# A change to a kernel

A Trainium2 kernel in Tile for eight cores. Each change is traced through the code before it is run; then its result is given, and at the end why.

## The reference

~~~python
import numpy as np
import jax
import jax.numpy as jnp
def _softmax(x, axis=-1):
    return jax.nn.softmax(x, axis=axis)
def _gelu(x):
    return jax.nn.gelu(x, approximate=True)
def _silu(x):
    return jax.nn.silu(x)
def _sigmoid(x):
    return jax.nn.sigmoid(x)
def _layernorm(x, axis=-1, eps=1e-05):
    m = jnp.mean(x, axis=axis, keepdims=True)
    v = jnp.var(x, axis=axis, keepdims=True)
    return (x - m) / jnp.sqrt(v + eps)
def _scatter_add(tgt, idx, src, axis=0):
    return tgt.at[idx].add(src)
def _segment_sum(src, seg, n):
    return jax.ops.segment_sum(src, seg, n)
kernel_name = 'mk_recurrent_d1_jaxref_r8_7c90e2'
def setup_float32(seed: int=0):
    np.random.seed(seed)
    _w = jnp.asarray
    def _L0_attn_setup():
        import jax, jax.numpy as jnp
        import numpy as np
        D_MODEL = 256
        NUM_HEADS = 16
        HEAD_DIM = D_MODEL // NUM_HEADS
        SCALE = HEAD_DIM ** (-0.5)
        ALPHA = 1.0
        key = jax.random.key(0)
        ks = jax.random.split(key, 9)
        B, T = (2, 256)
        s = 0.02
        w = lambda k: jax.random.normal(k, (D_MODEL, D_MODEL), jnp.float32) * s
        b = lambda k: jax.random.normal(k, (D_MODEL,), jnp.float32) * s
        return {'x': jax.random.normal(ks[0], (B, T, D_MODEL), jnp.float32), 'q_w': w(ks[1]), 'q_b': b(ks[2]), 'k_w': w(ks[3]), 'k_b': b(ks[4]), 'v_w': w(ks[5]), 'v_b': b(ks[6]), 'o_w': w(ks[7]), 'o_b': b(ks[8])}
    _L0_attn_in = _L0_attn_setup()
    def _L0_ffn_setup():
        import jax, jax.numpy as jnp
        import numpy as np
        NUM_EXPERTS = 8
        HIDDEN = 256
        INTER = 256
        TOP_K = 2
        key = jax.random.key(0)
        ks = jax.random.split(key, 7)
        hidden_states = jax.random.normal(ks[0], (4, 256, HIDDEN), dtype=jnp.float32)
        gate_w = jax.random.normal(ks[1], (HIDDEN, NUM_EXPERTS), dtype=jnp.float32) * 0.02
        fc1_w = jax.random.normal(ks[2], (NUM_EXPERTS, HIDDEN, INTER), dtype=jnp.float32) * 0.02
        fc1_b = jnp.zeros((NUM_EXPERTS, INTER), dtype=jnp.float32)
        fc2_w = jax.random.normal(ks[3], (NUM_EXPERTS, INTER, HIDDEN), dtype=jnp.float32) * 0.02
        fc2_b = jnp.zeros((NUM_EXPERTS, HIDDEN), dtype=jnp.float32)
        alpha = jax.random.normal(ks[4], (NUM_EXPERTS,), dtype=jnp.float32)
        return {'hidden_states': hidden_states, 'gate_w': gate_w, 'fc1_w': fc1_w, 'fc1_b': fc1_b, 'fc2_w': fc2_w, 'fc2_b': fc2_b, 'alpha': alpha}
    _L0_ffn_in = _L0_ffn_setup()
    _d = {'L0_attn_x': _L0_attn_in['x'], 'L0_attn_q_w': _L0_attn_in['q_w'], 'L0_attn_q_b': _L0_attn_in['q_b'], 'L0_attn_k_w': _L0_attn_in['k_w'], 'L0_attn_k_b': _L0_attn_in['k_b'], 'L0_attn_v_w': _L0_attn_in['v_w'], 'L0_attn_v_b': _L0_attn_in['v_b'], 'L0_attn_o_w': _L0_attn_in['o_w'], 'L0_attn_o_b': _L0_attn_in['o_b'], 'L0_ffn_gate_w': _L0_ffn_in['gate_w'], 'L0_ffn_fc1_w': _L0_ffn_in['fc1_w'], 'L0_ffn_fc1_b': _L0_ffn_in['fc1_b'], 'L0_ffn_fc2_w': _L0_ffn_in['fc2_w'], 'L0_ffn_fc2_b': _L0_ffn_in['fc2_b'], 'L0_ffn_alpha': _L0_ffn_in['alpha']}
    _x0 = _d['L0_attn_x']
    _d['L0_attn_x'] = jax.random.normal(jax.random.fold_in(jax.random.key(0), 1), (4, 1024, 256), dtype=_x0.dtype)
    del _x0
    return _d
def reference_float32(L0_attn_x, L0_attn_q_w, L0_attn_q_b, L0_attn_k_w, L0_attn_k_b, L0_attn_v_w, L0_attn_v_b, L0_attn_o_w, L0_attn_o_b, L0_ffn_gate_w, L0_ffn_fc1_w, L0_ffn_fc1_b, L0_ffn_fc2_w, L0_ffn_fc2_b, L0_ffn_alpha):
    def _L0_attn_ref(x, q_w, q_b, k_w, k_b, v_w, v_b, o_w, o_b):
        import jax, jax.numpy as jnp
        import numpy as np
        D_MODEL = 256
        NUM_HEADS = 16
        HEAD_DIM = D_MODEL // NUM_HEADS
        SCALE = HEAD_DIM ** (-0.5)
        ALPHA = 1.0
        B, T, D = x.shape
        H, HD = (NUM_HEADS, HEAD_DIM)
        def proj_split(w, bias):
            y = x @ w.T + bias
            return y.reshape(B, T, H, HD).transpose(0, 2, 1, 3).reshape(B * H, T, HD)
        Q = proj_split(q_w, q_b)
        K = proj_split(k_w, k_b)
        V = proj_split(v_w, v_b)
        S = jnp.einsum('hid,hjd->hij', K, Q) * SCALE
        idx = jnp.arange(T)
        delta = idx[:, None] - idx[None, :]
        decay = jnp.where(delta < 0, 0.0, -delta.astype(jnp.float32) ** ALPHA)
        S = jnp.where(delta < 0, -jnp.inf, S) + decay
        C = jax.nn.softmax(S, axis=-1)
        attn = jnp.einsum('hij,hjd->hid', C, V)
        attn = attn.reshape(B, H, T, HD).transpose(0, 2, 1, 3).reshape(B, T, D)
        return attn @ o_w.T + o_b
    def _L0_ffn_ref(hidden_states, gate_w, fc1_w, fc1_b, fc2_w, fc2_b, alpha):
        import jax, jax.numpy as jnp
        import numpy as np
        NUM_EXPERTS = 8
        HIDDEN = 256
        INTER = 256
        TOP_K = 2
        B, S, H = hidden_states.shape
        x = hidden_states.reshape(-1, H)
        probs = jax.nn.softmax(x @ gate_w, axis=-1)
        gate_score, gate_idx = jax.lax.top_k(probs, TOP_K)
        gate_score = gate_score / jnp.sum(gate_score, axis=-1, keepdims=True)
        onehot = jax.nn.one_hot(gate_idx, NUM_EXPERTS, dtype=x.dtype)
        combine = jnp.einsum('tk,tke->te', gate_score, onehot) * alpha[None, :]
        h = jnp.einsum('th,ehi->eti', x, fc1_w) + fc1_b[:, None, :]
        h = jax.nn.gelu(h, approximate=False)
        y = jnp.einsum('eti,eih->eth', h, fc2_w) + fc2_b[:, None, :]
        out = jnp.einsum('eth,te->th', y, combine)
        return out.reshape(B, S, H)
    x = L0_attn_x
    xn = _layernorm(x, axis=-1)
    s = _L0_attn_ref(xn, L0_attn_q_w, L0_attn_q_b, L0_attn_k_w, L0_attn_k_b, L0_attn_v_w, L0_attn_v_b, L0_attn_o_w, L0_attn_o_b)
    g = _silu(_L0_ffn_ref(xn, L0_ffn_gate_w, L0_ffn_fc1_w, L0_ffn_fc1_b, L0_ffn_fc2_w, L0_ffn_fc2_b, L0_ffn_alpha))
    x = x + s * g
    return x
_drawn_inputs = setup_float32
def setup_float32(seed=0):
    import zlib
    import numpy as np
    out = dict(_drawn_inputs(seed))
    spreads = {'L0_ffn_fc1_b': (0.0, 0.8), 'L0_ffn_fc2_b': (0.0, 0.8)}
    factors = {'L0_attn_q_w': 8.0,
     'L0_attn_q_b': 8.0,
     'L0_attn_k_w': 8.0,
     'L0_attn_k_b': 8.0,
     'L0_attn_v_w': 8.0,
     'L0_attn_v_b': 8.0,
     'L0_attn_o_w': 8.0,
     'L0_attn_o_b': 8.0,
     'L0_ffn_gate_w': 8.0,
     'L0_ffn_fc1_w': 8.0,
     'L0_ffn_fc2_w': 8.0,
     'L0_ffn_alpha': 8.0}
    for name, (base, spread) in spreads.items():
        noise = np.random.default_rng([zlib.crc32(name.encode()), seed]).standard_normal(out[name].shape)
        drawn = base * np.exp(spread * noise) if base else spread * noise
        out[name] = jnp.asarray(drawn.astype(out[name].dtype))
    for name, factor in factors.items():
        out[name] = (out[name] * factor).astype(out[name].dtype)
    return out
def setup_inputs():
    return {k: jnp.asarray(v).astype(jnp.bfloat16) for k, v in setup_float32(0).items()}
def reference(**inputs):
    out = reference_float32(**{k: v.astype(jnp.float32) for k, v in inputs.items()})
    return jax.tree.map(lambda v: v.astype(jnp.bfloat16), out)
~~~

## The kernel

This version passes the check below. Parts that the changes do not touch are left out, as marked.

~~~python
from contextlib import ExitStack
import concourse.bass as bass
from concourse import mybir
F32 = mybir.dt.float32
BF16 = mybir.dt.bfloat16
U32 = mybir.dt.uint32
ACTF = mybir.ActivationFunctionType
ALU = mybir.AluOpType
ENG = mybir.EngineType
AX = mybir.AxisListType
SHIFT = 25.0
HI = 75.0
LO = 68.0
EPS = 1e-5
def input_shard_spec():
    return {"L0_attn_x": (("core_a", "core_b"), None, None)}
def kernel(tc, ins, outs):
    nc = tc.nc
    out = outs[0]
    x = ins["L0_attn_x"]
    with ExitStack() as st:
        st.enter_context(nc.allow_low_precision(reason="bf16 operands, fp32 accumulation"))
        st.enter_context(nc.allow_non_contiguous_dma(reason="small bias loads"))
        sb = st.enter_context(tc.sbuf_pool(name="sb", bufs=1))
# ... lines 25 to 27 left out
        big = st.enter_context(tc.psum_pool(name="big", bufs=3))
        sm = st.enter_context(tc.psum_pool(name="sm", bufs=1))
        dram = st.enter_context(tc.tile_pool(name="dr", bufs=1, space=bass.MemoryType.DRAM))
        st.enter_context(tc.manual_schedule(
            engines={ENG.PE, ENG.Activation, ENG.DVE, ENG.Pool, ENG.SP}))
        xr = x[0].rearrange("(j p) d -> p j d", p=128)
        xa = sb.tile([128, 8, 256], BF16, name="xa")
        wnat = {n: sb.tile([128, 2, 256], BF16, name=f"w{n}n") for n in "qkvo"}
        qraw = sb.tile([1, 4, 4, 16], BF16, name="qraw")
        kraw = sb.tile([1, 4, 4, 16], BF16, name="kraw")
        vcol = sb.tile([128, 2], BF16, name="vcol")
        obraw = sb.tile([1, 256], BF16, name="obraw")
        qA = sb.tile([128, 4, 4, 32], BF16, name="qA")
        kA = sb.tile([128, 4, 4, 32], BF16, name="kA")
        qR = sb.tile([128, 128], BF16, name="qR")
        kR = sb.tile([128, 128], BF16, name="kR")
        gwt = sb.tile([128, 2, 8], BF16, name="gwt")
        f1 = sb.tile([128, 8, 2, 256], BF16, name="f1")
        f2 = sb.tile([128, 8, 2, 256], BF16, name="f2")
        fb1 = sb.tile([128, 8, 2], BF16, name="fb1")
        alp = sb.tile([128, 8], BF16, name="alp")
        def load_x(eng, t):
            js = slice(2 * t, 2 * t + 2)
            eng.dma_start(out=xa[:, js, :], in_=xr[:, js, :])
        def load_w(eng, n):
            eng.dma_start(
                out=wnat[n][:],
                in_=ins[f"L0_attn_{n}_w"][:, :].rearrange("(c p) d -> p c d", p=128),
            )
        def load_f(eng, t_, n, e):
            eng.dma_start(
                out=t_[:, e : e + 4],
                in_=ins[f"L0_ffn_{n}_w"][e : e + 4].rearrange("e (c p) i -> p e c i", p=128),
            )
        epst = sb.tile([128, 1], F32, name="epst")
        nc.vector.memset(epst[:], EPS)
        dum = sb.tile([128, 1], F32, name="dum")
# ... lines 65 to 81 left out
        def iota(ap, pat, base=0, cm=0):
            nc.gpsimd.iota(ap, pat, base=base, channel_multiplier=cm,
                           allow_small_or_imprecise_dtypes=True)
        pidx = sb.tile([128, 1], F32, name="pidx")
        idc = sb.tile([128, 128], F32, name="idc")
        jlo = sb.tile([128, 128], F32, name="jlo")
        irow = sb.tile([33, 128], F32, name="irow")
        thr = sb.tile([128, 1], F32, name="thr")
        par = sb.tile([128, 8], F32, name="par")
        hsrc = sb.tile([128, 2], F32, name="hsrc")
        wqT = sb.tile([128, 2, 16, 32], BF16, name="wqT")
        wkT = sb.tile([128, 2, 16, 32], BF16, name="wkT")
        VA = sb.tile([128, 8, 16, 32], BF16, name="VA")
        ones = sb.tile([128, 128], BF16, name="ones")
        cmb = sb.tile([128, 4, 32], BF16, name="cmb")
        cT = sb.tile([128, 4, 128], BF16, name="cT")
        fb2 = sb.tile([128, 256], BF16, name="fb2")
        obr = sb.tile([128, 256], BF16, name="obr")
        ident = sb.tile([128, 128], BF16, name="ident")
        hv = sb.tile([128, 1], F32, name="hv")
        perm = sb.tile([128, 128], BF16, name="perm")
        mA = sb.tile([128, 128], BF16, name="mA")
        eye = sb.tile([128, 2, 128], BF16, name="eye")
        r64 = sb.tile([128, 2], F32, name="r64")
        iota(pidx[:], [[0, 1]], cm=1)
        iota(idc[:], [[1, 128]])
        iota(jlo[:, 0:64], [[2, 64]])
        iota(jlo[:, 64:128], [[2, 64]], base=1)
# ... lines 110 to 112 left out
        warmt = sb.tile([128, 512], BF16, name="warmt")
# ... lines 114 to 125 left out
        nc.vector.memset(kA[32:33, :, :, 0:1], -1.0)
        nc.vector.tensor_scalar(out=ident[:], in0=idc[:], scalar1=pidx[:], scalar2=None,
                                op0=ALU.is_equal)
        iota(irow[:], [[2, 128]])
# ... lines 130 to 134 left out
        for g in range(2):
            iota(r64[64 * g : 64 * g + 64, :], [[64, 2]], cm=1)
        iota(par[:], [[1, 8]])
        nc.gpsimd.memset(ones[:], 1.0)
# ... lines 139 to 142 left out
        every = sb.tile([128, 4, 8, 256], BF16, name="every")
# ... lines 144 to 148 left out
        xo = sb.tile([128, 4, 256], BF16, name="xo")
        xor = x[0].rearrange("(t p h) d -> h p t d", t=4, p=128, h=2)
        nc.sync.dma_start(out=xo[:], in_=xor[bass.ds(h, 1)][0])
        load_f(nc.sync, f1, "fc1", 0)
        nc.sync.dma_start(out=vcol[:], in_=ins["L0_attn_v_b"][:].rearrange("(c p) -> p c", p=128))
        nc.sync.dma_start(out=obraw[:], in_=ins["L0_attn_o_b"][:].partition_broadcast(1))
        nc.sync.dma_start(
            out=fb1[:], in_=ins["L0_ffn_fc1_b"][:, :].rearrange("e (c p) -> p e c", p=128)
        )
        load_f(nc.sync, f1, "fc1", 4)
        nc.sync.dma_start(out=alp[:], in_=ins["L0_ffn_alpha"][:].partition_broadcast(128))
        load_w(nc.sync, "o")
        nc.sync.dma_start(out=fb2[0:8, :], in_=ins["L0_ffn_fc2_b"][:, :])
        load_f(nc.sync, f2, "fc2", 0)
        load_f(nc.sync, f2, "fc2", 4)
        def c_perm():
            nc.vector.tensor_copy(out=hv[:], in_=hsrc[:, bass.ds(h, 1)])
            nc.vector.tensor_scalar(out=jlo[:, 0:64], in0=jlo[:, 0:64], scalar1=hv[:],
                                    scalar2=None, op0=ALU.add)
            nc.vector.tensor_scalar(out=jlo[:, 64:128], in0=jlo[:, 64:128], scalar1=hv[:],
                                    scalar2=None, op0=ALU.subtract)
            nc.vector.tensor_scalar(out=perm[:], in0=jlo[:], scalar1=pidx[:], scalar2=None,
                                    op0=ALU.is_equal)
        def c_rows():
            nc.vector.tensor_copy(out=qR[32:33, :], in_=jlo[32:33, :])
            nc.vector.tensor_scalar(out=kR[32:33, :], in0=irow[32:33, :], scalar1=hv[32:33, :],
                                    scalar2=None, op0=ALU.add)
            nc.vector.tensor_copy(out=qA[0:1, :, :, 1:17], in_=qraw[:])
            nc.vector.tensor_scalar(out=kA[0:1, :, :, 1:17], in0=kraw[:], scalar1=0.25,
                                    scalar2=None, op0=ALU.mult)
        def mask_consts():
            for b in range(2):
                nc.vector.tensor_scalar(out=eye[:, b, :], in0=idc[:], scalar1=r64[:, b : b + 1],
                                        scalar2=None, op0=ALU.is_equal)
            th2 = sb.tile([128, 1], F32, name="th2")
            nc.vector.tensor_scalar(out=th2[:], in0=r64[:, 0:1], scalar1=2.0, scalar2=hv[:],
                                    op0=ALU.mult, op1=ALU.add)
            nc.vector.tensor_scalar(out=mA[:], in0=jlo[:], scalar1=th2[:], scalar2=-1.0e30,
                                    op0=ALU.is_gt, op1=ALU.mult)
        sel = sb.tile([128, 2, 32], BF16, name="sel")
        inv = sb.tile([128, 4, 2, 8], F32, name="inv")
        lov = sb.tile([128, 4, 2], F32, name="lov")
        mN = sb.tile([128, 2, 128], BF16, name="mN")
        mpad = sb.tile([128, 4, 4, 32], BF16, name="mpad")
        gm = sb.tile([128, 4, 8], F32, name="gm")
        mx0 = sb.tile([128, 2, 4, 4], F32, name="mx0")
        mx11 = sb.tile([128, 2], F32, name="mx11")
        gsqs = {}
        def guard_memsets():
            nc.gpsimd.memset(sel[:], 0.0)
            for g in range(4):
                nc.gpsimd.memset(sel[32 * g : 32 * g + 32, 0, g : g + 1], 1.0)
            nc.gpsimd.memset(inv[:], 0.0)
            for i in range(2, 8):
                for J in range(i + 1):
                    if (i, J) != (2, 1):
                        lim = HI + SHIFT + max(0, 128 * (i - J) - 127)
                        nc.gpsimd.memset(inv[:, i // 2, i % 2, J : J + 1], 1.0 / (lim * lim))
            nc.gpsimd.memset(lov[:, 0], 0.0)
            nc.gpsimd.memset(lov[:, 1:4], 1.0 / (LO - SHIFT))
            nc.gpsimd.memset(mpad[:], 0.0)
        def guard_consts():
            d1 = sb.tile([128, 2], F32, name="gd1")
            nc.vector.tensor_scalar(out=d1[:, 0:1], in0=thr[:], scalar1=4.0, scalar2=None,
                                    op0=ALU.is_ge)
            nc.vector.tensor_scalar(out=d1[:, 1:2], in0=thr[:], scalar1=64.0, scalar2=d1[:, 0:1],
                                    op0=ALU.is_le, op1=ALU.mult)
            nc.vector.tensor_scalar(out=sel[:, 0], in0=sel[:, 0], scalar1=d1[:, 1:2], scalar2=None,
                                    op0=ALU.mult)
            nc.vector.tensor_scalar(out=sel[:, 1], in0=sel[:, 0], scalar1=-1.0, scalar2=None,
                                    op0=ALU.mult)
        def guard_sq(t):
            gsq = gsqs[t] = sb.tile([128, 4, 512], BF16, name=f"gsq{t}")
            js = slice(2 * t, 2 * t + 2)
            q = QT[:, :, js, :].rearrange("p t j c -> p t (j c)")
            nc.gpsimd.tensor_tensor(out=gsq[:, :, 0:256], in0=q, in1=q, op=ALU.mult)
            e = nc.vector if t >= 2 else nc.gpsimd
            e.tensor_tensor(out=gsq[:, :, 256:384], in0=KT[t][:], in1=KT[t][:], op=ALU.mult)
            for j in range(2):
                e.tensor_tensor(
                    out=gsq[:, :, 384 + 64 * j : 448 + 64 * j], in0=QT[:, :, 2 * t + j, 0:64],
                    in1=KT[t][:, :, 64 * j : 64 * j + 64], op=ALU.mult)
        def guard_pe(t):
            tag = "oacc" if t == 2 else "mm"
            gp = sm.tile([128, 4, 128], F32, name=tag, tag=tag)
            for s_, a, b in ((0, 0, 3), (1, 3, 4)):
                for T in range(4):
                    nc.tensor.matmul(
                        out=gp[32 * T : 32 * T + 32, a:b, :], lhsT=sel[:, s_, :],
                        rhs=gsqs[t][:, T, 128 * a : 128 * b], start=s_ == 0, stop=True,
                        tile_position=(0, 32 * T), skip_group_check=True)
            nc.vector.tensor_reduce(out=gm[:, t, :], in_=gp[:].rearrange("p a (b c) -> p (a b) c", b=2), axis=AX.X,
                                    op=ALU.max)
        def guard_flag():
            cs = sb.tile([128, 74], F32, name="cs")
            q2 = sb.tile([128, 4, 2], F32, name="q2")
            c4 = cs[:, 0:64].rearrange("p (t b j) -> p t b j", t=4, b=2)
            bc = [128, 4, 2, 8]
            nc.vector.tensor_reduce(out=q2[:], in_=gm[:, :, 0:4].rearrange("p t (j b) -> p t j b", b=2),
                                    axis=AX.X, op=ALU.max)
            nc.vector.tensor_tensor(out=cs[:, 64:72].rearrange("p (t b) -> p t b", b=2),
                                    in0=gm[:, :, 6:8], in1=lov[:], op=ALU.mult)
            nc.vector.tensor_tensor(
                out=c4, in0=gm[:, :, 4:6].unsqueeze(3).to_broadcast(bc),
                in1=q2[:].rearrange("p t j -> p (t j)").unsqueeze(1).unsqueeze(1).to_broadcast(bc),
                op=ALU.mult)
            nc.vector.tensor_tensor(out=cs[:, 73:74], in0=mx11[:, 0:1], in1=mx11[:, 1:2], op=ALU.max)
            nc.vector.tensor_tensor(out=c4, in0=c4, in1=inv[:], op=ALU.mult)
            nc.vector.tensor_scalar(out=cs[:, 73:74], in0=cs[:, 73:74], scalar1=HI + 128.0,
                                    scalar2=None, op0=ALU.is_gt)
            nc.vector.tensor_reduce(out=cs[:, 72:73], in_=cs[:, 0:72], axis=AX.X, op=ALU.max)
            vio = sb.tile([128, 1], BF16, name="vio")
            nc.vector.tensor_scalar(out=vio[:], in0=cs[:, 72:73], scalar1=1.0,
                                    scalar2=cs[:, 73:74], op0=ALU.is_gt, op1=ALU.add)
            fp = sm.tile([1, 1], F32, name="mm", tag="mm")
            nc.tensor.matmul(out=fp[:], lhsT=vio[:], rhs=ones[:, 0:1], start=True, stop=True)
            f = sb.tile([1, 1], U32, name="flag")
            nc.vector.tensor_scalar(out=f[:], in0=fp[:], scalar1=1.0, scalar2=None, op0=ALU.min)
            return f
        def max_half(t, J, gp, mx):
            s_ = big.tile([128, 2, 512], F32, name="big", tag="big")
            for T in range(4):
                for g2 in range(2):
                    g = 2 * gp + g2
                    nc.tensor.matmul(
                        out=s_[:, g2, 128 * T : 128 * T + 128],
                        lhsT=KT[t][32 * g : 32 * g + 32, T, :],
                        rhs=QT[32 * g : 32 * g + 32, T, J, :], start=T == 0,
                        stop=T == 3 and J < 2 * t, tile_position=(32 * g, 0),
                        skip_group_check=True)
            if J >= 2 * t:
                for g2 in range(2):
                    r = slice(64 * g2, 64 * g2 + 64)
                    nc.tensor.matmul(
                        out=s_[:, g2, :].rearrange("p (t c) -> p t c", t=4),
                        lhsT=eye[r, J - 2 * t, :],
                        rhs=mA[r, :].unsqueeze(1).to_broadcast([64, 4, 128]),
                        start=False, stop=True, tile_position=(64 * g2, 0), skip_group_check=True)
            nc.vector.tensor_reduce(
                out=mx[:, J, 2 * gp : 2 * gp + 2, :],
                in_=s_[:].rearrange("p g (t c) -> p g t c", t=4), axis=AX.X, op=ALU.max)
        def pair_max(gp):
            s_ = big.tile([128, 2, 512], F32, name="big", tag="big")
            for T in range(4):
                for g2 in range(2):
                    g = 2 * gp + g2
                    nc.tensor.matmul(
                        out=s_[:, g2, 64 * T : 64 * T + 64],
                        lhsT=QT[32 * g : 32 * g + 32, T, 1, :],
                        rhs=KT[1][32 * g : 32 * g + 32, T, 0:64], start=T == 0, stop=T == 3,
                        tile_position=(32 * g, 0), skip_group_check=True)
            nc.vector.tensor_reduce(out=mx11[:, gp : gp + 1], in_=s_[:, :, 0:256], axis=AX.XY,
                                    op=ALU.max)
        def max_apply(t, mx, kp):
            m = mx[:, 0]
            if t:
                nc.vector.tensor_scalar(out=m, in0=m, scalar1=-256.0 * t, scalar2=None, op0=ALU.add)
            for J in range(1, 2 * t + 2):
                r = slice(64 if J == 2 * t + 1 else 0, 128)
                nc.vector.scalar_tensor_tensor(
                    out=mx[r, 0], in0=mx[r, J], scalar=128.0 * J - 256.0 * t, in1=mx[r, 0],
                    op0=ALU.add, op1=ALU.max)
            nc.vector.tensor_scalar(out=mpad[:, :, :, 18].rearrange("p t g -> p g t"), in0=m,
                                    scalar1=-1.0, scalar2=None, op0=ALU.mult)
            for T in range(4):
                nc.tensor.matmul(out=kp[:, T, :], lhsT=mpad[:, T].rearrange("p g d -> p (g d)"),
                                 rhs=ident[:], start=True, stop=True)
            nc.vector.tensor_tensor(out=KT[t][:], in0=KT[t][:], in1=kp, op=ALU.add)
        def true_max(t):
            nb = 2 * t + 2
            mx = sb.tile([128, nb, 4, 4], F32, name=f"mx{t}")
            for g in range(4):
                for T in range(4):
                    for J in range(0, nb, 4):
                        n = min(4, nb - J)
                        s_ = sm.tile([128, n, 128], F32, name="oacc", tag="oacc")
                        nc.tensor.matmul(
# ... lines 326 to 328 left out
                        if J + n == nb:
                            nc.vector.tensor_tensor(out=s_[:, n - 2 : n, :], in0=s_[:, n - 2 : n, :],
                                                    in1=mN[:], op=ALU.add)
                        nc.vector.tensor_reduce(out=mx[:, J : J + n, g, T], in_=s_[:], axis=AX.X,
                                                op=ALU.max)
            kp = sm.tile([128, 4, 128], F32, name="oacc", tag="oacc")
            max_apply(t, mx, kp[:])
        def if_flag(f):
            rv = nc.values_load(f[0:1, 0:1], engines=[ENG.PE, ENG.DVE], min_val=0, max_val=1)
            with tc.If(rv == 1):
                tok = sb.tile([128, 2], F32, name="tok")
                nc.vector.tensor_scalar(out=tok[:, 0:1], in0=pidx[:], scalar1=2.0, scalar2=hv[:],
                                        op0=ALU.mult, op1=ALU.add)
                nc.vector.tensor_scalar(out=tok[:, 1:2], in0=tok[:, 0:1], scalar1=-128.0, scalar2=None,
                                        op0=ALU.add)
                for b in range(2):
                    nc.vector.tensor_scalar(out=mN[:, b, :], in0=jlo[:], scalar1=tok[:, b : b + 1],
                                            scalar2=-1.0e30, op0=ALU.is_gt, op1=ALU.mult)
                for t in (1, 2, 3):
                    true_max(t)
        CQ = sb.tile([128, 4, 128], F32, name="CQ")
        CK = sb.tile([128, 4, 128], F32, name="CK")
        def cq_ck():
            for A, r, C, tag in ((qA, qR, CQ, "mm"), (kA, kR, CK, "oacc")):
                cp = sm.tile([128, 4, 128], F32, name=tag, tag=tag)
                for T in range(4):
                    nc.tensor.matmul(out=cp[:, T, :], lhsT=A[:, T].rearrange("o g d -> o (g d)"),
                                     rhs=r[:], start=True, stop=True)
                nc.scalar.activation(out=C[:], in_=cp[:], func=ACTF.Copy)
        wvT = sb.tile([128, 2, 256], BF16, name="wvT")
        woT = sb.tile([128, 2, 256], BF16, name="woT")
        def wtrans(n):
            tag = "mm" if n in "q" else "oacc"
            ps = sm.tile([128, 2, 256], BF16, name=tag, tag=tag)
            for oc in range(2):
                for kc in range(2):
                    nc.tensor.transpose(
                        out=ps[:, kc, oc * 128 : (oc + 1) * 128],
                        in_=wnat[n][:, oc, kc * 128 : (kc + 1) * 128],
                        identity=ident[:],
                    )
            return ps
        def wev(n, ps):
            if n in "qk":
                nc.scalar.activation(
                    out=(wqT if n == "q" else wkT)[:, :, :, 1:17],
                    in_=ps[:].rearrange("p c (h d) -> p c h d", d=16),
                    func=ACTF.Copy, scale=1.0 if n == "q" else 0.25,
                )
            else:
                if n == "v":
                    nc.scalar.activation(out=wvT[:], in_=ps[:], func=ACTF.Copy)
                else:
                    nc.vector.tensor_copy(out=woT[:], in_=ps[:])
        def fold_bias():
            bp = sm.tile([1, 256], F32, name="mm", tag="mm")
            for kc in range(2):
                nc.tensor.matmul(out=bp[:], lhsT=vcol[:, kc : kc + 1], rhs=woT[:, kc, :],
                                 start=kc == 0, stop=kc == 1)
            nc.vector.tensor_tensor(out=obr[0:1, :], in0=bp[:], in1=obraw[:], op=ALU.add)
        xn = sb.tile([128, 8, 256], BF16, name="xn")
        xnT = sb.tile([128, 2, 8, 128], BF16, name="xnT")
        QT = sb.tile([128, 4, 8, 128], BF16, name="QT")
        KT = [sb.tile([128, 4, 128], BF16, name=f"KT{t}") for t in range(4)]
        lnb = {}
        mvs = sb.tile([128, 8, 2], F32, name="mvs")
        def ln_stats(t):
            st6 = lnp.tile([128, 2, 6], F32, name="st6")
            mv = mvs[:, 2 * t : 2 * t + 2, :]
            rs = lnp.tile([128, 2], F32, name="rs")
            for i in range(2):
                nc.vector.bn_stats(out=st6[:, i, :], in_=xa[:, 2 * t + i, :])
            for i in range(2):
                nc.vector.bn_aggr(out=mv[:, i, :], in_=st6[:, i, :])
            nc.scalar.activation(out=rs[:], in_=mv[:, :, 1], func=ACTF.Sqrt, bias=epst[:])
            lnb[t] = (mv, rs)
        def ln_apply(t):
            mv, rs = lnb[t]
            nc.vector.reciprocal(out=rs[:], in_=rs[:])
            for i in range(2):
                nc.vector.tensor_scalar(
                    out=xn[:, 2 * t + i, :], in0=xa[:, 2 * t + i, :], scalar1=mv[:, i, 0:1],
                    scalar2=rs[:, i : i + 1], op0=ALU.subtract, op1=ALU.mult,
                )
        def trans(t):
            ps = (sm.tile([128, 2, 2, 128], F32, name="mm", tag="mm") if t else
                  big.tile([128, 2, 2, 128], F32, name="big", tag="big"))
            for kc in range(2):
                for i in range(2):
                    nc.tensor.matmul(
                        out=ps[:, kc, i, :], lhsT=xn[:, 2 * t + i, kc * 128 : (kc + 1) * 128],
                        rhs=perm[:], start=True, stop=True,
                    )
            nc.scalar.activation(out=xnT[:, :, 2 * t : 2 * t + 2, :], in_=ps[:], func=ACTF.Copy)
        qps = {}
        kvs = {}
        def q_mm(t):
            qp = qps[t] = big.tile([128, 4, 256], F32, name="big", tag="big")
            for T in range(4):
                for kc in range(2):
                    nc.tensor.matmul(
                        out=qp[:, T, :], lhsT=wqT[:, kc, 4 * T : 4 * T + 4, :],
                        rhs=xnT[:, kc, 2 * t : 2 * t + 2, :], start=kc == 0, stop=kc == 1,
                    )
        def q_ev(t):
            nc.vector.tensor_tensor(
                out=QT[:, :, 2 * t : 2 * t + 2, :],
                in0=qps[t][:].rearrange("p t (j c) -> p t j c", j=2),
                in1=CQ[:].unsqueeze(2).to_broadcast([128, 4, 2, 128]), op=ALU.add)
        def k_mm(t):
            kt = big.tile([128, 4, 128], F32, name="big", tag="big")
            kvs[t] = [kt]
            kp = kt[:]
            for T in range(4):
                for kc in range(2):
                    nc.tensor.matmul(
                        out=kp[:, T, :], lhsT=wkT[:, kc, 4 * T : 4 * T + 4, :],
                        rhs=xnT[:, kc, 2 * t : 2 * t + 2, 0:64], start=kc == 0, stop=kc == 1,
                    )
        def v_mm(t):
            vp = sm.tile([128, 2, 256], F32, name="oacc", tag="oacc")
            kvs[t].append(vp)
            for i in range(2):
                for kc in range(2):
                    nc.tensor.matmul(
                        out=vp[:, i, :], lhsT=xnT[:, kc, 2 * t + i, :], rhs=wvT[:, kc, :],
                        start=kc == 0, stop=kc == 1,
                    )
        def k_ev(t):
            nc.vector.tensor_tensor(
                out=KT[t][:], in0=kvs[t][0][:],
                in1=CK[:], op=ALU.add)
        def v_ev(t):
            nc.scalar.activation(
                out=VA[:, 2 * t : 2 * t + 2, :, 1:17],
                in_=kvs[t][1][:].rearrange("p j (h d) -> p j h d", d=16), func=ACTF.Copy)
        def warm(n):
            wp = big.tile([128, 2, 512], F32, name="big", tag="big")
            for i in range(n):
                nc.tensor.matmul(out=wp[:, 0, :], lhsT=warmt[:, 0:128], rhs=warmt[:],
                                 start=True, stop=True)
        xoT = sb.tile([128, 2, 512], BF16, name="xoT")
        G = sb.tile([128, 8, 512], BF16, name="G")
        fb1f = sb.tile([128, 8, 2], F32, name="fb1f")
        def router_pe():
            ps = big.tile([128, 2, 512], F32, name="big", tag="big")
            for kc in range(2):
                for J in range(8):
                    nc.tensor.matmul(
                        out=ps[:, kc, 64 * J : 64 * J + 64],
                        lhsT=xa[:, J, kc * 128 : (kc + 1) * 128], rhs=perm[:, 0:64],
                        start=True, stop=True)
            nc.scalar.activation(out=xoT[:], in_=ps[:], func=ACTF.Copy)
        def router_lg():
            lgp = sm.tile([128, 5, 8], F32, name="mm", tag="mm")
            for t in range(4):
                for kc in range(2):
                    nc.tensor.matmul(out=lgp[:, t, :], lhsT=xoT[:, kc, 128 * t : 128 * t + 128],
                                     rhs=gwt[:, kc, :], start=kc == 0, stop=kc == 1)
            for kc in range(2):
                nc.tensor.matmul(out=lgp[:, 4, :], lhsT=ones[:], rhs=gwt[:, kc, :],
                                 start=kc == 0, stop=kc == 1)
            return lgp
        def gelu_table():
            nc.scalar.activation(out=dum[:], in_=epst[:], func=ACTF.Gelu)
        def fb1c():
            nc.vector.tensor_copy(out=fb1f[:], in_=fb1[:])
        def router_mh():
            mh = sb.tile([128, 2, 8, 2], BF16, name="mh")
            nc.vector.tensor_copy(out=mh[:, 0], in_=mvs[:])
            nc.vector.tensor_tensor(out=mh[:, 1], in0=mvs[:], in1=mh[:, 0], op=ALU.subtract)
            return mh
        def router_stats(mh):
            sp = sm.tile([128, 4, 2], F32, name="mm", tag="mm")
# ... lines 503 to 509 left out
            mv2 = sb.tile([128, 4, 2], F32, name="mv2")
            rs2 = sb.tile([128, 4], F32, name="rs2")
# ... lines 512 to 514 left out
        def router_dve(lgp, rst):
            mv2, rs2 = rst
            gs = sb.tile([128, 8], F32, name="gs")
            nc.vector.tensor_copy(out=gs[:], in_=lgp[:, 4, :])
            lg = sb.tile([128, 4, 8], F32, name="lg")
            nmg = sb.tile([128, 4, 8], F32, name="nmg")
            bc = [128, 4, 8]
            nc.vector.reciprocal(out=rs2[:], in_=rs2[:])
            nc.vector.tensor_tensor(out=nmg[:], in0=gs[:].unsqueeze(1).to_broadcast(bc),
                                    in1=mv2[:, :, 0:1].to_broadcast(bc), op=ALU.mult)
            nc.vector.tensor_tensor(out=lg[:], in0=lgp[:, 0:4, :], in1=nmg[:], op=ALU.subtract)
            return lg, rs2, bc
        def router_dve1(r):
            lg, rs2, bc = r
            nc.vector.tensor_tensor(out=lg[:], in0=lg[:],
                                    in1=rs2[:].unsqueeze(2).to_broadcast(bc), op=ALU.mult)
            mx = sb.tile([128, 4, 8], F32, name="mx")
            mi = sb.tile([128, 4, 8], U32, name="mi")
# ... lines 533 to 536 left out
            mif = sb.tile([128, 4, 2], F32, name="mif")
            nc.vector.tensor_copy(out=mif[:], in_=mi[:, :, 0:2])
            dl = sb.tile([128, 4], F32, name="dl")
            ex = sb.tile([128, 4], F32, name="ex")
            w12 = sb.tile([128, 4, 2], F32, name="w12")
            nc.vector.tensor_tensor(out=dl[:], in0=mx[:, :, 1], in1=mx[:, :, 0], op=ALU.subtract)
            oh = sb.tile([128, 4, 2, 8], F32, name="oh")
            bc4 = [128, 4, 2, 8]
            nc.vector.tensor_tensor(
                out=oh[:], in0=par[:].unsqueeze(1).unsqueeze(1).to_broadcast(bc4),
                in1=mif[:].unsqueeze(3).to_broadcast(bc4), op=ALU.is_equal)
            return lg, oh, dl, ex, w12, bc, bc4
        def router_exp(r):
            nc.scalar.activation(out=r[3][:], in_=r[2][:], func=ACTF.Tanh, scale=0.5)
        def router_dve2(r):
            lg, oh, dl, ex, w12, bc, bc4 = r
            for k in range(2):
                nc.vector.tensor_scalar(out=w12[:, :, k], in0=ex[:], scalar1=k - 0.5, scalar2=0.5,
                                        op0=ALU.mult, op1=ALU.add)
            nc.vector.tensor_tensor(out=oh[:], in0=oh[:],
                                    in1=w12[:].unsqueeze(3).to_broadcast(bc4), op=ALU.mult)
            nc.vector.tensor_tensor(out=lg[:], in0=oh[:, :, 0, :], in1=oh[:, :, 1, :], op=ALU.add)
            nc.vector.tensor_tensor(out=cmb[:, :, 0:8], in0=lg[:],
                                    in1=alp[:].unsqueeze(1).to_broadcast(bc), op=ALU.mult)
        def router_out():
            cps = sm.tile([32, 4, 128], BF16, name="mm", tag="mm")
            for t in range(4):
                nc.tensor.transpose(out=cps[:, t, :], in_=cmb[:, t, :], identity=ident[:])
            nc.vector.tensor_copy(out=cT[0:32], in_=cps[:])
            cd = dram.tile([8, 512], BF16, name="cd")
            nc.sync.dma_start(out=cd[:], in_=cT[0:8].rearrange("p t c -> p (t c)"))
            for e in range(0, 8, 4):
                nc.sync.dma_start(out=G[:, e : e + 4], in_=cd[e : e + 4, :].partition_broadcast(128))
        hT = sb.tile([128, 8, 2, 512], BF16, name="hT")
        def ffn1(e):
            hp = big.tile([128, 2, 512], F32, name="big", tag="big")
            for ic in range(2):
                for kc in range(2):
                    nc.tensor.matmul(
                        out=hp[:, ic, :], lhsT=f1[:, e, kc, ic * 128 : (ic + 1) * 128],
                        rhs=xnT[:, kc, :, 0:64], start=kc == 0, stop=kc == 1,
                    )
            for ic in range(2):
                nc.scalar.activation(out=hT[:, e, ic, :], in_=hp[:, ic, :], func=ACTF.Gelu,
                                     bias=fb1f[:, e, ic : ic + 1])
        def hmul(e):
            (nc.gpsimd if e < 3 else nc.vector).tensor_tensor(
                out=hT[:, e], in0=hT[:, e], in1=G[:, e].unsqueeze(1).to_broadcast([128, 2, 512]),
                op=ALU.mult)
        gt = sb.tile([128, 4, 256], F32, name="gt")
        HE = [3, 4, 5, 0, 6, 7, 1, 2]
        def ffn2(a):
            box = {}
            def first(i):
                if i == 0:
                    box["fp"] = sm.tile([128, 2, 256], F32, name="mm", tag="mm")
                nc.tensor.matmul(out=box["fp"][:, i, :], lhsT=cT[:, 2 * a + i, :], rhs=fb2[:],
                                 start=i == 0, stop=False, skip_group_check=True)
            def mid(i, e, ic):
                c = 128 * (2 * a + i)
                nc.tensor.matmul(
                    out=box["fp"][:, i, :], lhsT=hT[:, e, ic, c : c + 128], rhs=f2[:, e, ic, :],
                    start=False, stop=e == HE[-1] and ic == 1, skip_group_check=True)
            def last():
                th = wk.tile([128, 2, 256], F32, name="th")
                nc.scalar.activation(out=th[:], in_=box["fp"][:], func=ACTF.Tanh, scale=0.5)
                nc.vector.scalar_tensor_tensor(out=gt[:, 2 * a : 2 * a + 2, :], in0=th[:],
                                               scalar=1.0, in1=box["fp"][:], op0=ALU.add,
                                               op1=ALU.mult)
            l = [lambda i=i: first(i) for i in range(2)]
            for e in HE:
                for ic in range(2):
                    for i in range(2):
                        l.append(lambda i=i, e=e, ic=ic: mid(i, e, ic))
            l.append(last)
            return l
        oaccs = {}
        Ps = {}
        aTs = {}
        def qk_exp(t, J):
            imm = float(128 * J - 256 * t)
            odd = J == 2 * t + 1
            w = 64 if odd else 128
            lo = 128 - w
            Ps[t, J] = []
            for gp in range(2):
                P = pb.tile([128, 2, 4, 128], BF16, name="P")
                Ps[t, J].append(P)
                s = big.tile([128, 2, 512], F32, name="big", tag="big")
                for T in range(4):
                    for g2 in range(2):
                        g = 2 * gp + g2
                        nc.tensor.matmul(
                            out=s[:, g2, T * w : T * w + w],
                            lhsT=QT[32 * g : 32 * g + 32, T, J, :],
                            rhs=KT[t][32 * g : 32 * g + 32, T, lo:128],
                            start=T == 0, stop=T == 3 and J < 2 * t,
                            tile_position=(32 * g, 0), skip_group_check=True,
                        )
                if J >= 2 * t:
                    for g2 in range(2):
                        r = slice(64 * g2, 64 * g2 + 64)
                        nc.tensor.matmul(
                            out=s[:, g2, 0 : 4 * w].rearrange(
                                "p (t c) -> p t c", t=4)[:, :, 0:64],
                            lhsT=mA[r, :],
                            rhs=eye[r, 0, 0:64].unsqueeze(1).to_broadcast([64, 4, 64]),
                            start=False, stop=True, tile_position=(64 * g2, 0),
                            skip_group_check=True)
                nc.scalar.activation(
                    out=P[:, :, :, lo:128],
                    in_=s[:, :, 0 : 4 * w].rearrange("p g (t c) -> p g t c", t=4),
                    func=ACTF.Exp, bias=imm)
        def pv(t, J):
            if J == 0:
                oaccs[t] = sm.tile([128, 4, 128], F32, name="oacc", tag="oacc")
            P = Ps.pop((t, J))
            lo = 64 if J == 2 * t + 1 else 0
            for T in range(4):
                for g in range(4):
                    nc.tensor.matmul(
                        out=oaccs[t][32 * g : 32 * g + 32, T, lo:128],
                        lhsT=VA[:, J, 4 * T + g, :], rhs=P[g // 2][:, g % 2, T, lo:128],
                        start=J == 0 and T == 0, stop=J == 2 * t + 1,
                        tile_position=(0, 32 * g), skip_group_check=True)
        def pv_rows(t, J):
            if J == 0:
                oaccs[t] = sm.tile([128, 16, 32], F32, name="oacc", tag="oacc")
            P = Ps.pop((t, J))
            lo = 64 if J == 2 * t + 1 else 0
            for g in range(4):
                for T in range(4):
                    nc.tensor.matmul(
                        out=oaccs[t][lo:128, 4 * T + g, 0:17], lhsT=P[g // 2][:, g % 2, T, lo:128],
                        rhs=VA[:, J, 4 * T + g, 0:17], start=J == 0 and g == 0 and T == 0,
                        stop=J == 2 * t + 1, tile_position=(0, lo), skip_group_check=True)
        def norm_rows(t):
            o = oaccs[t]
            rc = wk.tile([128, 16, 1], F32, name="rc")
            nc.vector.reciprocal(out=rc[:], in_=o[:, :, 0:1])
            at = wk.tile([128, 16, 16], BF16, name="at")
            nc.vector.tensor_tensor(out=at[:], in0=o[:, :, 1:17],
                                    in1=rc[:].to_broadcast([128, 16, 16]), op=ALU.mult)
            return at
        def ev_o(t):
            os_ = wk.tile([128, 4, 128], BF16, name="os")
            nc.vector.tensor_copy(out=os_[:], in_=oaccs[t][:])
            return os_
        def norm(os_, tag):
            tp = sm.tile([128, 4, 4, 32], BF16, name=tag, tag=tag)
            for T in range(4):
                nc.tensor.transpose(out=tp[:, T].rearrange("p g d -> p (g d)"), in_=os_[:, T, :],
                                    identity=ident[:])
            rc = wk.tile([128, 4, 4, 1], F32, name="rc")
            nc.vector.reciprocal(out=rc[:], in_=tp[:, :, :, 0:1])
            at = wk.tile([128, 16, 16], BF16, name="at")
            nc.vector.tensor_tensor(out=at[:].rearrange("p (t g) d -> p t g d", t=4),
                                    in0=tp[:, :, :, 1:17],
                                    in1=rc[:].to_broadcast([128, 4, 4, 16]), op=ALU.mult)
            return at
        def trans_o(t, at, tag):
            aps = sm.tile([128, 2, 128], BF16, name=tag, tag=tag)
            atf = at[:].rearrange("p h d -> p (h d)")
            for kc in range(2):
                nc.tensor.transpose(out=aps[:, kc, :], in_=atf[:, kc * 128 : (kc + 1) * 128],
                                    identity=ident[:])
            aTs[t] = sb.tile([128, 2, 128], BF16, name=f"aT{t}")
            nc.vector.tensor_copy(out=aTs[t][:], in_=aps[:])
        def final(t, n, k):
            sp = sm.tile([128, n, 256], F32, name="mm", tag="mm")
            for i in range(n):
                nc.tensor.matmul(out=sp[:, i, :], lhsT=ones[:], rhs=obr[:], start=i == 0,
                                 stop=False, skip_group_check=True)
                for kc in range(2):
                    nc.tensor.matmul(out=sp[:, i, :], lhsT=aTs[t + i][:, kc, :], rhs=woT[:, kc, :],
                                     start=False, stop=kc == 1, skip_group_check=True)
            ts = slice(t, t + n)
            v = wk.tile([128, n, 256], F32, name="v")
            nc.vector.scalar_tensor_tensor(out=v[:], in0=gt[:, ts, :], scalar=0.5, in1=sp[:],
                                           op0=ALU.mult, op1=ALU.mult)
            ot = sb.tile([128, n, 256], BF16, name=f"ot{t}")
            nc.vector.tensor_tensor(out=ot[:], in0=v[:], in1=xo[:, ts, :], op=ALU.add)
            ev = every[:, ts] if n == 1 else every[:, ts].rearrange("p t r d -> p r t d")
            src = ot[:, 0, :] if n == 1 else ot[:]
            inc = 0
            for i in range(n):
                inc += cc.remote_dma_broadcast_einops(
                    every[:, t + i], ot[:, i, :], remote_sem=cc.sems[k],
                    repeat="R p f -> S p R f")
            cc.wait_inc(cc.sems[k], inc, acquire=[every[:, ts]])
            orr = out[:, :, :].rearrange("b (t p h) d -> t p b (h d)", t=4, p=128, h=2)
            for i in range(n):
                nc.sync.dma_start(
                    out=orr[t + i], in_=every[:, t + i].rearrange("p (b h) d -> p b (h d)", h=2))
        guard_memsets()
        warm(5)
        c_perm()
        pq = wtrans("q")
# ... lines 735 to 739 left out
        c_rows()
        warm(3)
        trans(0)
        wev("k", pk)
        ln_stats(2)
        ln_apply(1)
        warm(4)
        cq_ck()
        q_mm(0)
# ... lines 749 to 781 left out
        k_mm(2)
        ffn1(1)
        rr = router_dve1(rr)
        router_exp(rr)
        k_ev(2)
        v_mm(2)
        v_ev(2)
        router_dve2(rr)
        q_mm(3)
        guard_sq(2)
        ffn1(2)
        router_out()
        q_ev(3)
        k_mm(3)
        k_ev(3)
        v_mm(3)
        v_ev(3)
        guard_sq(3)
        ffn1(3)
        ffn1(4)
        guard_pe(0)
        pair_max(0)
        ffn1(5)
        guard_pe(1)
        pair_max(1)
        guard_pe(2)
        guard_pe(3)
        hmul(0)
        ffn1(6)
        ffn1(7)
        po = wtrans("o")
        fA = guard_flag()
        wev("o", po)
        fold_bias()
        warm(3)
        fa, fb = ffn2(1), ffn2(0)
        def fill(l, n):
            for _ in range(min(n, len(l))):
                l.pop(0)()
        if_flag(fA)
        for e in (1, 2, 3, 4):
            hmul(e)
        for e in (5, 6, 7):
            hmul(e)
        units = [(t, J) for t in (2, 3, 1, 0) for J in range(2 * t + 2)]
        pieces = [(0, J, gp, mx0) for J in range(2) for gp in range(2)]
        nfill = {0: 5, 1: 6, 2: 6, 3: 6, 4: 6, 5: 6, 6: 4, 7: 6, 8: 4, 9: 6, 10: 6, 11: 5, 12: 4}
        def hot(t, n):
            for _ in range(n):
                nc.tensor.matmul(out=oaccs[t][:].rearrange("p a b -> p (a b)"), lhsT=warmt[:, 0:128],
                                 rhs=warmt[:], start=False, stop=True, skip_group_check=True)
        pend = []
        done = {}
        todo = []
        for k, (t, J) in enumerate(units):
            qk_exp(t, J)
            pend.append((t, J))
            fill(fa or fb, nfill.get(k, 0))
            if k >= 13 and todo:
                todo.pop(0)()
            while len(pend) > 1:
                u = pend.pop(0)
                if u[0] == 0:
                    pv_rows(*u)
                else:
                    pv(*u)
                if k >= 13:
                    hot(u[0], 1)
                if u[1] == 2 * u[0] + 1:
                    tt = u[0]
                    done[tt] = ev_o(tt)
                    def n_(tt=tt):
                        done[tt] = norm(done[tt], "mm")
                    todo += [n_, lambda tt=tt: trans_o(tt, done[tt], "mm")]
                    if tt == 3:
                        todo.append(lambda: final(2, 2, 0))
                    if tt == 1:
                        todo.append(lambda: final(1, 1, 1))
            if k in (6, 8, 13, 14):
                max_half(*pieces.pop(0))
            if k == 16:
                kp = big.tile([128, 4, 128], F32, name="big", tag="big")
                max_apply(0, mx0, kp[:])
        while todo:
            todo.pop(0)()
        pv_rows(*pend.pop(0))
        at = norm_rows(0)
        trans_o(0, at, "oacc")
        final(0, 1, 2)
~~~

## The check

Each version is built for the chip and then run in the instruction-level simulator with its race detector on. The run must end, and the outputs must be finite and agree with the reference within bounds. A version can fail by a data race, a semaphore race, a deadlock, NaN or inf, wrong values, a read of memory that it has not written, or a refusal by the build. The simulator fills memory that was never written with NaN and refuses most reads of bytes that still belong to an earlier tile. Tile gives a tile its slot at its first write; tiles of one tag take their slots in the order in which the code first writes them, while other ready work may be reordered; a deadlock over slots is found when the kernel is built.

## Change 1, to the kernel above

~~~diff
--- before.py
+++ after.py
@@ -176,7 +176,16 @@
             nc.vector.tensor_copy(out=qA[0:1, :, :, 1:17], in_=qraw[:])
             nc.vector.tensor_scalar(out=kA[0:1, :, :, 1:17], in0=kraw[:], scalar1=0.25,
                                     scalar2=None, op0=ALU.mult)
+        mmin = sb.tile([128, 64], BF16, name="mmin")
         def mask_consts():
+            kt_ = sb.tile([128, 3], F32, name="kt_")
+            nc.vector.tensor_scalar(out=kt_[:, 0:1], in0=hv[:], scalar1=-1.0, scalar2=1.0,
+                                    op0=ALU.mult, op1=ALU.add)
+            nc.vector.tensor_scalar(out=kt_[:, 1:2], in0=pidx[:], scalar1=64.0, scalar2=kt_[:, 0:1],
+                                    op0=ALU.is_ge, op1=ALU.mult)
+            nc.vector.tensor_tensor(out=kt_[:, 2:3], in0=kt_[:, 1:2], in1=r64[:, 0:1], op=ALU.add)
+            nc.vector.tensor_scalar(out=mmin[:], in0=idc[:, 0:64], scalar1=kt_[:, 2:3],
+                                    scalar2=3.0e38, op0=ALU.is_ge, op1=ALU.mult)
             for b in range(2):
                 nc.vector.tensor_scalar(out=eye[:, b, :], in0=idc[:], scalar1=r64[:, b : b + 1],
                                         scalar2=None, op0=ALU.is_equal)
@@ -630,10 +639,10 @@
                             out=s[:, g2, T * w : T * w + w],
                             lhsT=QT[32 * g : 32 * g + 32, T, J, :],
                             rhs=KT[t][32 * g : 32 * g + 32, T, lo:128],
-                            start=T == 0, stop=T == 3 and J < 2 * t,
+                            start=T == 0, stop=T == 3 and (t > 0 or J < 2 * t),
                             tile_position=(32 * g, 0), skip_group_check=True,
                         )
-                if J >= 2 * t:
+                if J >= 2 * t and not t:
                     for g2 in range(2):
                         r = slice(64 * g2, 64 * g2 + 64)
                         nc.tensor.matmul(
@@ -647,6 +656,10 @@
                     out=P[:, :, :, lo:128],
                     in_=s[:, :, 0 : 4 * w].rearrange("p g (t c) -> p g t c", t=4),
                     func=ACTF.Exp, bias=imm)
+                if J >= 2 * t and t:
+                    pm = P[:, :, :, lo : lo + 64].rearrange("p g t c -> p (g t) c")
+                    nc.vector.tensor_tensor(out=pm, in0=pm, op=ALU.min,
+                                            in1=mmin[:].unsqueeze(1).to_broadcast([128, 8, 64]))
         def pv(t, J):
             if J == 0:
                 oaccs[t] = sm.tile([128, 4, 128], F32, name="oacc", tag="oacc")
@@ -825,7 +838,8 @@
             hmul(e)
         units = [(t, J) for t in (2, 3, 1, 0) for J in range(2 * t + 2)]
         pieces = [(0, J, gp, mx0) for J in range(2) for gp in range(2)]
-        nfill = {0: 5, 1: 6, 2: 6, 3: 6, 4: 6, 5: 6, 6: 4, 7: 6, 8: 4, 9: 6, 10: 6, 11: 5, 12: 4}
+        nfill = {0: 5, 1: 6, 2: 5, 3: 5, 4: 5, 5: 6, 6: 3,
+                 8: 6, 9: 2, 10: 7, 11: 3, 12: 7, 13: 3, 14: 7}
         def hot(t, n):
             for _ in range(n):
                 nc.tensor.matmul(out=oaccs[t][:].rearrange("p a b -> p (a b)"), lhsT=warmt[:, 0:128],
@@ -837,7 +851,8 @@
             qk_exp(t, J)
             pend.append((t, J))
             fill(fa or fb, nfill.get(k, 0))
-            if k >= 13 and todo:
+            slot = k == 7 or k >= 15
+            if slot and todo:
                 todo.pop(0)()
             while len(pend) > 1:
                 u = pend.pop(0)
@@ -845,8 +860,8 @@
                     pv_rows(*u)
                 else:
                     pv(*u)
-                if k >= 13:
-                    hot(u[0], 1)
+                if k >= 15:
+                    hot(u[0], 2 if k == 17 else 1)
                 if u[1] == 2 * u[0] + 1:
                     tt = u[0]
                     done[tt] = ev_o(tt)
@@ -857,9 +872,11 @@
                         todo.append(lambda: final(2, 2, 0))
                     if tt == 1:
                         todo.append(lambda: final(1, 1, 1))
-            if k in (6, 8, 13, 14):
+            if slot and todo:
+                todo.pop(0)()
+            if k in (7, 9, 11, 13):
                 max_half(*pieces.pop(0))
-            if k == 16:
+            if k == 15:
                 kp = big.tile([128, 4, 128], F32, name="big", tag="big")
                 max_apply(0, mx0, kp[:])
         while todo:
~~~

### Trace

1. Hunks in order.
 - `mask_consts` gains tile `kt_` [128,3] F32 and fills `mmin` [128,64] BF16 with four DVE instructions that read `hv`, `pidx`, `r64`, `idc`.
 - `qk_exp`: for t > 0 the score group in `s` (tag "big") now stops at T == 3.
 - The mask matmul remains only for t == 0.
 - After the Exp, for t > 0 and J >= 2t, a DVE `min` works in place on 64 columns of `P`.
 - `nfill` is redistributed.
 - `slot` (k == 7 or k >= 15) replaces k >= 13 for `todo`, with a second pop after the pv loop (tags "mm", "oacc").
 - `hot` starts at 15, with two matmuls at 17.
 - `max_half` moves to k = 7, 9, 11, 13, and `max_apply` to k = 15.

2. Is `mmin` the same mask as the removed matmul? The old one gave out[p,c] = mA[c,p], which is -1e30 where `jlo[p] > 2*c + h`. After `c_perm`, jlo is 2p+h for p < 64 and 2q+1-h for p = 64+q. So p < 64 keeps c >= p. For p >= 64, h = 0 keeps c >= q+1 and h = 1 keeps c >= q. The new threshold is `r64[:, 0:1]` = p mod 64 plus (p >= 64)·(1-h). At p = 0 it is 0; at p = 64, h = 0 it is 1; at p = 127, h = 1 it is 63. All match, and equality falls on the kept side in both versions.

3. Operands of the new constants. `scalar1` immediate with a [128,1] F32 `scalar2` is the form `th2` already uses with `hv`. `kt_[:, 0:1]` is read by the next DVE instruction; a same-engine read after write needs a semaphore, and these are tile accesses that the framework tracks. 3.0e38 is below the bf16 maximum, near 3.39e38, so `mmin` holds only 0 and a finite number. The growth is 140 bytes a partition before padding. The call to `mask_consts` is in left-out lines; `eye` and `mA`, made by the same function, are needed by the printed `max_half`.

4. Columns masked. For J = 2t, w = 128 and lo = 0, so `P[:, :, :, 0:64]` is clamped; that is the range the old matmul masked. Columns 64:128 belong to local tokens at least 128 beyond the tile start, so nothing is masked there. For J = 2t+1, w = 64 and lo = 64, so 64:128 is clamped, again the old range. In `P` [128,2,4,128] the g step is 512 and the t step 128, so "(g t)" merges to 8 steps of 128. `in1` broadcasts to [128,8,64]. Shapes agree, both inputs are bf16 in SBUF on all partitions.

5. PSUM flags. `start=T == 0` clears a bank per g2, and T = 1..3 write disjoint columns of that bank without start. With t > 0, T == 3 stops the group and no further matmul follows. For t = 0, J is 0 or 1, both >= 0, so `stop` is false and the mask matmul closes the group as before. The Exp reads `0 : 4 * w`, all written.

6. What does Exp now see in masked cells? The rows built in `cq_ck` carry j - i, and the guard's lim = HI + SHIFT shows SHIFT subtracted. In a diagonal block j - i reaches 127, so the exponent is about 102 + S. With S near 0 this exceeds fp32 range, so `P` very likely holds +inf in masked corners for a while.

7. Does that inf escape? The in-place op is `ALU.min`: min(inf, 0) = 0, where a product would have given NaN. Kept cells are limited by the guard to about exp(75), far below 3e38. The only reader of `P` is `pv` (these units have t > 0), issued an iteration later and ordered after the DVE write by the tile dependency. The stated condition on finiteness is on outputs. Whether the simulator also rejects an infinite intermediate is not shown by a printed line, and the Trainium skill does not say; this stays the open risk.

8. Reuse of `P`: both the min and `pv` are accesses of the tile, so a later `P` in the same slot waits for them. DVE then waits on ACT and PE on DVE, all forward in program order.

9. Fill count. Each `ffn2` list has 2 + 32 + 1 = 35 entries. New sums: k = 0..6 gives 5+6+5+5+5+6+3 = 35, so `fa` ends with its `last` at k = 6. Then k = 8..14 gives 6+2+7+3+7+3+7 = 35, so `fb` ends at k = 14. Nothing is stranded.

10. Tag "mm" with one slot. k = 6 finishes (2,5), runs `ev_o(2)` and queues two items. k = 7 pops `norm` before pv and `trans_o(2)` after it; both lie between the two ffn2 tiles. During k = 8..14 `slot` is false, so no other "mm" tile enters while `box["fp"]` of `fb` is live. k = 14 finishes t = 3. k = 15 pops norm then trans_o, k = 16 pops `final(2, 2, 0)`. Could an early `final` read missing data? `aTs[2]` came at k = 7, `aTs[3]` at 15, `gt[2:4]` at 6.

11. Last trips. k = 18 finishes (1,3); the post-loop pop runs norm. k = 19 pops trans_o, then `final(1, 1, 1)`, with `gt[0:2]` ready since k = 14. `todo` is empty afterwards, and `pv_rows(0,1)` with `final(0, 1, 2)` follow. The cc slots stay in order 0, 1, 2.

12. `hot` at k = 15..19 runs after pv and before `ev_o`, on a live `oaccs`. At k = 17, u = (1,2), two instead of one. The left-out fill of `warmt` is not guessed at; the earlier version already added it to accumulators of t = 3, 1 and 0.

13. Maxima. Four pieces go at 7, 9, 11, 13; `max_apply` at 15 then reads all four quarters of `mx0`. It rewrites `KT[0]` before `qk_exp(0, 0)` at k = 18, and every `max_half` read precedes it. Its `kp` is a "big" tile whose predecessors are already consumed in order.

14. Weighing. Mask algebra, slots, counts and ordering all close. The riskiest new access is Exp writing possible +inf into `P`, closed for the result by `op=ALU.min` against the zeros of `mmin` before `pv` reads. If it fails, the likeliest form is E from a check on intermediates. The forecast is a pass.

Verdict before the run: it passes the check (chance of passing: 69 in 100).

### Result

The version produced NaN or inf.

~~~text
concourse.bass_interp.WorkerFailure: Worker process crashed during simulation: 1 (exit code 1), 2 (exit code 1), 3 (exit code 1), 4 (exit code 1), 5 (exit code 1), 6 (exit code 1), 7 (exit code 1), 8 (exit code 1)
Worker 1 raised bass_rust.NonfiniteError: dt.float32@big_1298_set:[[1024, 128], [1, 1024]]_acted has 520 nonfinite elements, 0.396728515625%
(The other workers' errors are in this exception's `raised`, and on stderr.)
~~~

## Trying a fix

Step 6 found this fault; step 7's `min` acts too late. `big_1298` is the fp32 score tile under Exp, and 128 × 1024 elements, 520 nonfinite, fit J = 2t with w = 128. The masked scores in `s` have to be made hugely negative before Exp, still on DVE.

~~~diff
--- before.py
+++ after.py
@@ -184,7 +184,8 @@
             nc.vector.tensor_scalar(out=kt_[:, 1:2], in0=pidx[:], scalar1=64.0, scalar2=kt_[:, 0:1],
                                     op0=ALU.is_ge, op1=ALU.mult)
-            nc.vector.tensor_tensor(out=kt_[:, 2:3], in0=kt_[:, 1:2], in1=r64[:, 0:1], op=ALU.add)
+            nc.vector.tensor_scalar(out=kt_[:, 2:3], in0=kt_[:, 1:2], scalar1=r64[:, 0:1],
+                                    scalar2=-0.5, op0=ALU.add, op1=ALU.add)
             nc.vector.tensor_scalar(out=mmin[:], in0=idc[:, 0:64], scalar1=kt_[:, 2:3],
-                                    scalar2=3.0e38, op0=ALU.is_ge, op1=ALU.mult)
+                                    scalar2=-1.0e30, op0=ALU.is_le, op1=ALU.mult)
             for b in range(2):
                 nc.vector.tensor_scalar(out=eye[:, b, :], in0=idc[:], scalar1=r64[:, b : b + 1],
@@ -653,12 +654,13 @@
                             start=False, stop=True, tile_position=(64 * g2, 0),
                             skip_group_check=True)
+                if J >= 2 * t and t:
+                    sv = s[:, :, 0 : 4 * w].rearrange("p g (t c) -> p g t c", t=4)[:, :, :, 0:64]
+                    nc.vector.tensor_tensor(
+                        out=sv, in0=sv, op=ALU.add,
+                        in1=mmin[:].unsqueeze(1).unsqueeze(1).to_broadcast([128, 2, 4, 64]))
                 nc.scalar.activation(
                     out=P[:, :, :, lo:128],
                     in_=s[:, :, 0 : 4 * w].rearrange("p g (t c) -> p g t c", t=4),
                     func=ACTF.Exp, bias=imm)
-                if J >= 2 * t and t:
-                    pm = P[:, :, :, lo : lo + 64].rearrange("p g t c -> p (g t) c")
-                    nc.vector.tensor_tensor(out=pm, in0=pm, op=ALU.min,
-                                            in1=mmin[:].unsqueeze(1).to_broadcast([128, 8, 64]))
         def pv(t, J):
             if J == 0:
~~~

Masked cells reach Exp near -1e30 and give zero, as the removed matmul made them; kept cells gain zero. The half-step threshold turns integer c < K into `is_le`. New risks are the in-place PSUM add with three free dimensions and the DVE step between PE and ACT; `true_max` adds `mN` to PSUM in place, and `guard_flag` uses equally deep patterns. Fill, slots and tile order stay unchanged, so a pass is likely. Chance of passing: 87 in 100.

The patched version passed the check.

The run confirms that no nonfinite value is left with the mask added on DVE before Exp; the patched version was not run on a chip. The patch cures the fault. It gives up the clamp after Exp: for diagonal blocks with `t > 0`, Exp now waits for DVE. "have to be made hugely negative" is too strong: capping the masked scores below the overflow point before Exp, with the later `min` kept, should also do (not run).

## Why change 1 failed

The deciding rule comes from the message: an activation's result must be finite, even if a later instruction clamps it. Before the change the `mA`/`eye` matmul protected these cells, by adding -1e30 to the cells of `s` with j > i before Exp read it. For `t > 0` nothing did so any more.

On a chip only the checker objects: min against 0 replaces an oversized or infinite masked value with 0 before `pv` reads it (not run).

The trace in hindsight. Step 7 went wrong: "The stated condition on finiteness is on outputs." The check also lists "NaN or inf" as a failure in its own right, apart from the condition on outputs. Step 6 had already found an exponent past the fp32 range and "very likely" +inf. Together these pointed to a failure by inf.

Step 7 instead followed the inf only to `pv`, and called the checker's treatment of intermediates open. Step 14 then ranked a nearly certain event below the pass, although it named a check on intermediates as the likeliest failure. What was assumed without checking is that a value clamped one instruction later is never inspected.

The evidence was in `func=ACTF.Exp, bias=imm` placed before the `op=ALU.min`, together with the removed matmul that had stood before Exp. The patched version keeps the boundary of step 2, written with a half step and `is_le`; it moves the mask before Exp and turns the `min` into an add of -1e30.

The recounts in steps 2, 9 and 10 hold: the mask algebra matches, both fill sums are 35, and (2, 5) and (3, 7) are popped at k = 6 and k = 14.

To carry over. When a causal mask moves from before an exponential to after it, compute the largest exponent over the masked cells too. If it passes about 88.7 in fp32, this check reports the infinity at the activation, even though a later min removes it.
